# A change to a kernel

A Trainium2 kernel in raw Bass. Each change is traced through the code before it is run; then its result is given, and at the end why.

## The inputs

From the reference program:

~~~python
kernel_name = 'mk_gnn_preln_d2_gnn_r8_6f7f41'
~~~

The reference program's inputs, by name, type and shape:

~~~text
x: float32 [6250, 96]
src: int32 [106250]
dst: int32 [106250]
edge_attr_4: float32 [106250, 4]
edge_weight: float32 [106250]
L0_gnn_W_node: float32 [96, 96]
L0_gnn_b_node: float32 [96]
L0_gnn_g_node: float32 [96]
L0_gnn_beta_node: float32 [96]
L0_gnn_W_edge: float32 [4, 96]
L0_gnn_b_edge: float32 [96]
L0_gnn_g_edge: float32 [96]
L0_gnn_beta_edge: float32 [96]
L0_gnn_W_msg: float32 [288, 96]
L0_gnn_b_msg: float32 [96]
L0_gnn_g_msg: float32 [96]
L0_gnn_beta_msg: float32 [96]
L1_gnn_W1: float32 [96, 96]
L1_gnn_b1: float32 [96]
L1_gnn_W2: float32 [96, 96]
L1_gnn_b2: float32 [96]
~~~

## The kernel

This version passes the check below. Parts that the changes do not touch are left out, as marked.

~~~python
import numpy as np
import concourse.bass as bass
from concourse import mybir
ALU = mybir.AluOpType
ACT = mybir.ActivationFunctionType
AX = mybir.AxisListType
F32 = mybir.dt.float32
BF16 = mybir.dt.bfloat16
I32 = mybir.dt.int32
ds = bass.ds
N, D, E, DE = 6250, 96, 106250, 4
EPS = 1e-5
P = 128
TQ, QC, RC = 4, 4, 4
QE = TQ * P
NCH = -(-E // (QE * QC * RC)) * RC
NQ = NCH * QC
NT = NQ * TQ
EP = NT * P
NIT = NCH // RC
GC = RC - 1
QR = QC * RC
TR = QR * TQ
CT = QC * TQ
LASTV = E - (NQ - 1) * QE
QB = NQ // 2
NCOL = NT + TR
W = 64
# ... lines 29 to 31 left out
NB, NPART = 50, 125
HB = 5
NIB = NB // (2 * HB)
HALVES = ((0, 3), (3, HB))
# ... lines 36 to 38 left out
CREDIT = QR
def nth(n):
    return n + 1 + CREDIT
class Kernel:
    pass
def allocate(nc, k):
# ... lines 45 to 52 left out
    k.xs = sb("xs", [NPART, NB, D])
    k.nfT = sb("nfT", [P, N])
    k.aggT = sb("aggT", [P, NPAD])
    k.tables = sb("tables", [NPART, NB, 2, D])
    k.gathered = sb("gathered", [P, TR, D])
    k.src_cols = sb("src_cols", [P, NCOL], I32)
    k.src_stage = sb("src_stage", [P, TR], I32)
# ... lines 60 to 69 left out
    k.w_node = sb("w_node", [P, D])
# ... lines 71 to 77 left out
    k.b_gcn = sb("b_gcn", [NPART, 2, D])
    k.b_msg_row = sb("b_msg_row", [P, D])
    k.sq_sum = sb("sq_sum", [1, D])
    k.dinv = sb("dinv", [NPART, NB])
    k.rstd = sb("rstd", [NPART, NB])
    k.shift = sb("shift", [NPART, NB])
    k.stats = sb("stats", [NPART, NB, 6])
    k.small = sb("small", [NPART, 4, NB])
    k.deg = sb("deg", [NPART, 3, NB])
    k.edge_stats = sb("edge_stats", [D, NQ, 6])
    k.node_stats = sb("node_stats", [D, 2 * NIB * 2, 6])
# ... lines 89 to 92 left out
    ring = k.gathered[:, :, :].rearrange("p t d -> p (t d)")
    hT_at = TR * D - 2 * HB * NPART
    k.hT = ring[:, hT_at:].rearrange("p (a b c) -> p a b c", a=2, b=HB)
    k.h = ring[0:NPART, hT_at - 2 * HB * D:hT_at].rearrange("p (a b c) -> p a b c", a=2, b=HB)
# ... lines 97 to 108 left out
    k.estack = view([2, QC * QE], BF16, KS)
    k.edgeT = view([2, QE])
    passes_at = at[0]
    k.drow = view([2, QC * QE], BF16)
    k.p2w = view([2 * QC, 2 * D], BF16)
# ... lines 114 to 120 left out
    k.p2_room = view([2, NB // XL * NS * D], BF16, NPART)
    at[0] = 0
    k.sumT = view([2, HB, NPART])
    k.nodeT = view([2, HB, NPART])
    k.mix_room = view([2, HB, D], parts=NPART)
    k.bank = [nc.alloc_psum_tensor(f"bank{i}", [P, 512], F32) for i in range(8)]
    k.gather_tab = nc.dram_tensor("gather_tab", [N, D], F32).ap()
    k.stash_tab = nc.dram_tensor("stash_tab", [P, NIT, CT * D], F32).ap()
# ... lines 129 to 137 left out
def named(nc, k, *names):
    for n in names:
        if n not in k.sems:
            k.sems[n] = nc.alloc_semaphore(n)
    return [k.sems[n] for n in names]
def linker(eng, sem):
    n = [0]
    def link(ins):
        n[0] += 1
        ins.then_inc(sem, 1)
        eng.wait_ge(sem, n[0])
    return link
COLUMNS = ("L0_gnn_b_node", "L0_gnn_g_node", "L0_gnn_beta_node", "L0_gnn_b_edge", "L0_gnn_g_edge",
           "L0_gnn_beta_edge", "L0_gnn_g_msg", "L0_gnn_beta_msg")
def col(k, name):
    i = COLUMNS.index(name)
    return k.cols[:, i:i + 1]
# ... lines 155 to 162 left out
def move_windows(nc, k, move):
    sems = named(nc, k, "move_link", "move_clipped", "move_stored")
    link_sem, clipped, stored = sems
    with nc.Block() as block:
        @block.vector
        def _(dve):
            link = linker(dve, link_sem)
            link(dve.tensor_scalar(k.rel_rows[:, :, :], k.rel_rows[:, :, :], float(-move), None, ALU.add))
            link(dve.tensor_scalar(k.rel_cols[:, :, :], k.rel_cols[:, :, :], float(-move), None, ALU.add))
            link(dve.tensor_scalar(k.base_all[:, :], k.base_all[:, :], float(move), None, ALU.add))
# ... lines 173 to 179 left out
def affine(dve, link, k, o, what):
    c = k.aff
    link(dve.reciprocal(c[:, o + 3:o + 4], c[:, o + 2:o + 3]))
    link(dve.tensor_tensor(c[:, o + 4:o + 5], c[:, o + 3:o + 4], col(k, f"L0_gnn_g_{what}"), ALU.mult))
    link(dve.tensor_tensor(c[:, o + 5:o + 6], c[:, o:o + 1], c[:, o + 4:o + 5], ALU.mult))
    link(dve.tensor_tensor(c[:, o + 5:o + 6], col(k, f"L0_gnn_beta_{what}"), c[:, o + 5:o + 6], ALU.subtract))
def layernorm_sums(dve, link, k):
    st = k.stats[:, :, :]
    m0, m1, v0, v1 = st[:, :, 1], st[:, :, 4], st[:, :, 2], st[:, :, 5]
    mean, half, var = k.small[:, 0, :], k.small[:, 1, :], k.small[:, 2, :]
    dve.tensor_tensor(mean, m0, m1, ALU.add)
    dve.tensor_tensor(var, v0, v1, ALU.add)
    link(dve.tensor_tensor(half, m0, m1, ALU.subtract))
    link(dve.scalar_tensor_tensor(half, half, 0.25, half, ALU.mult, ALU.mult))
    link(dve.scalar_tensor_tensor(var, var, 1.0 / D, half, ALU.mult, ALU.add))
# ... lines 195 to 197 left out
def tile_of(t, n):
    return t[:, ds(n, 1), :].rearrange("p a d -> p (a d)")
def half_turns(eng, step):
    with eng.Fori(0, NIB - 1) as it:
        for half in range(2):
            step(it * 2 + half, half, True)
    for half in range(2):
        step((NIB - 1) * 2 + half, half, False)
def normal_rows(act, k, g, half, turned, h_done):
    act.wait_ge(turned, nth(g - 2))
    for t in range(HB):
        n = g * HB + t
        ins = act.activation(k.h[:, half, t, :], tile_of(k.xs, n), ACT.Relu,
                             bias=k.shift[:, ds(n, 1)], scale=k.rstd[:, ds(n, 1)])
    ins.then_inc(h_done, 1)
def turn_rows(pe, k, bank, g, half, h_done, hT_done, turned):
    pe.wait_ge(h_done, nth(g))
    pe.wait_ge(hT_done, nth(g - 1))
    for i, (lo, hi) in enumerate(HALVES):
        for t in range(lo, hi):
            ins = pe.transpose(k.bank[bank + i][0:D, (t - lo) * NPART:(t - lo + 1) * NPART], k.h[:, half, t, :],
                               k.ident[0:NPART, 0:NPART])
    ins.then_inc(turned, 1)
def columns_out(dve, k, bank, g, half, turned, products_done, hT_done):
    dve.wait_ge(turned, nth(g))
    dve.wait_ge(products_done, nth(g - 2))
    for i, (lo, hi) in enumerate(HALVES):
        ins = dve.tensor_copy(k.hT[0:D, half, lo:hi, :].rearrange("p t n -> p (t n)"),
                              k.bank[bank + i][0:D, 0:(hi - lo) * NPART])
    ins.then_inc(hT_done, 1)
def tile_of_turn(x, g, t):
    return x[:, :, :].rearrange("p (g t) d -> p g t d", t=HB)[:, ds(g, 1), t, :].rearrange("p a d -> p (a d)")
XL = 5
SB = 4
def first_phase(nc, k, a, ring):
# ... lines 233 to 239 stand in the diff
    sems = named(nc, k, *names)
# ... lines 241 to 247 stand in the diff
    p2_stored = (p2_stored0, p2_stored1)
    x_landed = named(nc, k, *[f"x_landed{i}" for i in range(XL)])
    landed, tab_stored = (rows_landed_a, rows_landed_b), (tab_stored0, tab_stored1)
    message = MessagePass(nc, k, ring)
    stash_landed, k.stash_saved = ({c: nc.alloc_semaphore(f"stash_{name}{c}") for c in range(1, RC)}
                                   for name in ("landed", "saved"))
    NI, CI = NCH // 2, 2
    QI = CI * QC
    FW = DE * EP // P
    room = k.gathered[:, :, :].rearrange("p t d -> p (t d)")
    dst_q = room[0:QB, 0:2 * QE].bitcast(I32).rearrange("p (b e) -> p b e", b=2)
    spans = room[0:QB, 2 * QE:4 * QE].rearrange("p (b e) -> p b e", b=2)
    dst_p = room[:, 4 * QE:4 * QE + NT].bitcast(I32)
    weight_p = room[:, 4 * QE + NT:4 * QE + 2 * NT]
    span_row = k.bank[5][0:1, 0:QB]
# ... lines 263 to 265 left out
    with nc.Block() as block:
        @block.sync
        def _(sp):
# ... lines 269 to 278 left out
            early = [(k.w12[0:D, 0:D], wm[0:D, :]), (k.w12[0:D, D:2 * D], wm[D:2 * D, :]),
                     (k.w_node[0:D, :], a["L0_gnn_W_node"])]
            early += [(k.cols[:, i:i + 1], a[name].unsqueeze(1)) for i, name in enumerate(COLUMNS)]
            for dst, src in early:
                sp.dma_start(dst, src).then_inc(early_landed, 16)
            sp.dma_start(k.src_cols[:, :], a["src"]).then_inc(src_landed, 16)
# ... lines 285 to 293 left out
            late += [(k.b_gcn[:, i, :], a[name].unsqueeze(0).broadcast_to([NPART, D]))
                     for i, name in enumerate(("L1_gnn_b1", "L1_gnn_b2"))]
            for dst, src in late:
                sp.dma_start(dst, src).then_inc(weights_landed, 16)
            for i in range(NS):
                sp.wait_ge(edge_part, i + 1)
# ... lines 300 to 304 left out
            with sp.Fori(0, NIB) as it:
                for half in range(2):
                    g = it * 2 + half
                    sp.wait_ge(copied, nth(g))
                    sp.dma_start(tab[:, ds(g * HB, HB), :], k.tables[:, ds(g * HB, HB), 0, :])\
# ... lines 310 to 317 left out
            with sp.Fori(0, NI) as it:
                for c in range(CI):
                    sp.wait_ge(edge_mm, nth(it * QI + (c - 2) * QC + QC - 1))
# ... lines 321 to 325 left out
            message.sync(sp)
        @block.gpsimd
        def _(pool):
            link = linker(pool, pool_link)
            for t in (k.w12, k.w_node, k.w3, k.w3e):
# ... lines 331 to 344 left out
                link(pool.iota(k.node_of_row[r * W:(r + 1) * W, :], [[0, 1]], 0, 1, allow_small_or_imprecise_dtypes=True))
            for t in (k.ones[:, :],):
                link(pool.memset(t, 1.0))
            for t in (k.sq_sum[:, :], k.aff_lhs[:, :, :], k.aff_node[:, :], k.nfT[D:P, :]):
                link(pool.memset(t, 0.0))
            link(pool.memset(k.nfT[D:D + 1, :], 1.0))
            link(pool.memset(k.aggT[:, :], 0.0))
            pool.sem_inc(sums_cleared, 1)
            for i in range(NS - 1):
                pool.wait_ge(edge_part, i + 1)
                pool.tensor_tensor(k.w_edge[:, :], k.w_edge[:, :], k.w_edge_parts[:, i, :], ALU.subtract)\
                    .then_inc(edge_rest, 1)
                pool.tensor_tensor(k.edge_raw, k.edge_raw, k.edge_parts[:, i, :], ALU.subtract).then_inc(edge_rest, 1)
            pool.wait_ge(edge_rest, 2 * (NS - 1))
            edge_parts(k, pool.tensor_copy, NS - 1).then_inc(edge_part, 1)
# ... lines 360 to 372 stand in the diff
                pe.sem_inc(s, CREDIT)
            pe.wait_ge(consts_ready, 1)
            pe.wait_ge(span_ready, 1)
            pe.transpose(span_row, k.span[:, 0:1], k.ident[0:QB, 0:QB]).then_inc(span_turned, 1)
            pe.wait_ge(early_landed, 16 * (3 + len(COLUMNS)))
            def turn(g, half):
                turn_rows(pe, k, 0, g, half, h_done, hT_done, turned)
            def products(g, half, more):
                if more or half == 0:
                    turn(g + 1, 1 - half)
                pe.wait_ge(hT_done, nth(g))
                pe.wait_ge(copied, nth(g - 1))
                for t in range(HB):
# ... lines 386 to 401 stand in the diff
                    n = it * QI + q
                    if q % QC == 0:
                        pe.wait_ge(landed[q // QC], it * 16 + 16)
                    pe.wait_ge(edge_act, nth(n - SB))
                    pe.matmul(k.bank[q % SB][0:D, :], k.w_edge_stack[:, :],
                              k.estack[:, q // QC, (q % QC) * QE:(q % QC + 1) * QE], start=True, stop=True)\
                      .then_inc(edge_mm, 1)
            pe.wait_ge(shift_ready, 1)
            pe.matmul(k.bank[2][:, 0:D], k.aff_lhs[:, 0, :], k.w3[0:D, :], start=True, stop=True).then_inc(shift_done, 1)
            pe.wait_ge(w3e_ready, 1)
            pe.wait_ge(flag_done, 1)
            pe.wait_ge(nf_done, nth(2 * NIB - 1))
            message.tensor(pe)
        @block.scalar
        def _(act):
            for s in (h_done, copied):
                act.sem_inc(s, CREDIT)
            act.wait_ge(edge_landed, 32)
            edge_parts(k, act.copy, 0).then_inc(edge_part, 1)
            act.wait_ge(var_ready, 1)
            act.wait_ge(consts_ready, 1)
            act.activation(k.small[:, 3, :], k.small[:, 2, :], ACT.Sqrt, bias=k.eps[0:NPART, :]).then_inc(root_done, 1)
            act.wait_ge(norm_ready, 1)
            def copy_out(g, half, more):
                if more:
                    normal_rows(act, k, g + 2, half, turned, h_done)
                act.wait_ge(w12_done, nth(g))
                for b in range(-(-HB // 2)):
                    tiles = min(2, HB - 2 * b)
                    ins = act.copy(k.tables[:, ds(g * HB + 2 * b, tiles), :, :].rearrange("p a s d -> p (a s d)"),
                                   k.bank[2 + b][0:NPART, 0:tiles * 2 * D])
                ins.then_inc(copied, 1)
            for half in range(2):
                normal_rows(act, k, half, half, turned, h_done)
            half_turns(act, copy_out)
            act.wait_ge(copied, nth(2 * NIB - 1))
            act.wait_ge(parts_stored, 16 * NS)
            for i in range(XL):
                if i >= 2:
                    act.wait_ge(p2_stored[i % 2], 16 * (i // 2))
                for s, at in enumerate((0, 2, 1)):
# ... lines 443 to 446 left out
            act.sem_inc(edge_act, CREDIT)
            with act.Fori(0, NI) as it:
                for q in range(QI):
# ... lines 450 to 452 left out
                    act.activation(edge_buffer(k, q), k.bank[q % SB][0:D, :], ACT.Relu,
                                   bias=col(k, "L0_gnn_b_edge")).then_inc(edge_act, 1)
# ... lines 455 to 457 left out
            message.scalar(act)
        @block.vector
        def _(dve):
            link = linker(dve, dve_link)
            message.credit(dve)
            dve.memset(k.hT[D:P, :, :, :], 0.0).then_inc(hT_done, CREDIT)
            dve.wait_ge(dst_landed, 48)
            link(dve.tensor_copy(k.rel_rows[:, :, :], dst_q))
            link(dve.tensor_reduce(k.base_q[:, :], k.rel_rows[:, :, :], AX.X, ALU.min))
            dve.sem_inc(base_ready, 1)
            link(dve.tensor_tensor(k.rel_rows[:, :, :], k.rel_rows[:, :, :],
                                   k.base_q[:, :].unsqueeze(2).broadcast_to([QB, 2, QE]), ALU.subtract))
            link(dve.scalar_tensor_tensor(spans, k.rel_rows[:, :, :], FAR / 2, k.rel_rows[:, :, :], ALU.is_lt, ALU.mult))
            link(dve.tensor_reduce(k.span[:, 0:1], spans, AX.XY, ALU.max))
            dve.sem_inc(span_ready, 1)
            for b in range(NB):
                if b % XB == 0:
                    dve.wait_ge(x_landed[b // XB], 16)
                ins = dve.bn_stats(k.stats[:, b, :], k.xs[:, b, :])
            link(ins)
            layernorm_sums(dve, link, k)
            dve.sem_inc(var_ready, 1)
# ... lines 480 to 505 stand in the diff
                    dve.wait_ge(p2_part, NS * i + s + 1)
                    dve.tensor_tensor(rest, rest, p2_piece(k, i % 2)[:, :, at, :], ALU.subtract).then_inc(p2_rest, 1)
            dve.wait_ge(base_back, 16)
            dve.wait_ge(cols_ready, 2)
            link(dve.tensor_tensor(k.rel_cols[:, :, :], k.rel_cols[:, :, :],
                                   k.base_all[:, :].unsqueeze(2).broadcast_to([P, NQ, TQ]), ALU.subtract))
            clip_windows(dve, link, k, clipped)
            dve.wait_ge(span_turned, 1)
            link(dve.tensor_reduce(k.span[0:1, 1:2], span_row, AX.X, ALU.max))
            link(dve.tensor_scalar(k.flag[:, :], k.span[0:1, 1:2], float(W), None, ALU.is_ge))
            dve.sem_inc(flag_done, 1)
            dve.wait_ge(parts_stored, 16 * NS)
            link(dve.memset(k.edgeT[D:P, :, :], 0.0))
            link(dve.memset(k.edgeT[D:D + 1, :, :], 1.0))
            dve.sem_inc(edge_stat, CREDIT)
            with dve.Fori(0, NI) as it:
                for q in range(QI):
                    n = it * QI + q
                    dve.wait_ge(edge_act, nth(n))
                    dve.bn_stats(tile_of(k.edge_stats, n), edge_buffer(k, q)).then_inc(edge_stat, 1)
            dve.wait_ge(edge_stat, nth(NQ - 1))
            link(dve.bn_stats(k.edge_stats[:, NQ - 1, :], edge_buffer(k, NQ - 1)[:, 0:LASTV]))
# ... lines 528 to 532 left out
            dve.wait_ge(sums_cleared, 1)
# ... lines 534 to 538 left out
            link(dve.tensor_tensor(k.w3e[D:D + 1, :], k.bank[2][D:D + 1, 0:D], k.b_msg_row[D:D + 1, :], ALU.add))
            dve.sem_inc(w3e_ready, 1)
            message.vector(dve)
    end_phase(nc, sems + x_landed + message.sems)
def load_stack(sp, k, room, chunk):
    return sp.dma_start(k.estack[:, room, :], k.edge_tab[:, ds(chunk * QC * QE, QC * QE)].unsqueeze(0)
                        .broadcast_to([NS, NS * DE, QC * QE]))
# ... lines 546 to 552 left out
def gather_tiles(pool, k, c, landed):
    for t in range(c * CT, (c + 1) * CT):
        pool.indirect_dma_start(k.gathered[:, t, :], None, k.gather_tab,
                                bass.IndirectOffsetOnAxis(ap=k.src_stage[:, t:t + 1], axis=0)).then_inc(landed[c], 16)
def stash_place(n):
    return 1 + (n - NIT) % GC
def stash_uses(c):
    return sum(stash_place(n) == c for n in range(NIT))
def stash_rows(pool, k, landed, saved, staged, turns):
    def gather(n, i):
        c = stash_place(i)
        pool.tensor_copy(k.src_stage[:, c * CT:(c + 1) * CT], k.src_cols[:, ds(n * TR, CT)]).then_inc(staged, 1)
        pool.wait_ge(staged, n + 1)
        pool.sem_inc(turns, 1)
        gather_tiles(pool, k, c, landed)
    def save(n, i, times):
        c = stash_place(i)
        pool.wait_ge(landed[c], times * (16 * CT))
        pool.sem_inc(turns, 1)
        pool.dma_start(k.stash_tab[:, ds(n, 1), :].rearrange("p a w -> p (a w)"),
                       k.gathered[:, c * CT:(c + 1) * CT, :].rearrange("p t d -> p (t d)")).then_inc(saved[c], 16)
    for i in range(GC):
        gather(i, i)
        if i >= 1:
            save(i - 1, i - 1, 1)
    with pool.Fori(1, NIT // GC) as it:
        for i in range(GC):
            pool.wait_ge(saved[stash_place(i)], it * 16)
            pool.sem_inc(turns, 1)
            gather(it * GC + i, i)
            save(it * GC + i - 1, (i - 1) % GC, it + 1 if i else it)
    for n in range(NIT - NIT % GC, NIT):
# ... lines 585 to 600 stand in the diff
    for c in range(first, RC):
        act.copy(k.src_stage[:, c * CT:(c + 1) * CT], k.src_cols[:, c * CT:(c + 1) * CT]).then_inc(staged, 1)
def stage_next(act, k, it, c, ring, staged):
    act.wait_ge(ring[c], it * (16 * CT) + 16 * CT)
    act.copy(k.src_stage[:, c * CT:(c + 1) * CT], k.src_cols[:, ds((it + 1) * TR + c * CT, CT)]).then_inc(staged, 1)
def window_base(eng, k, n):
    return eng.value_load(k.base_int[0:1, ds(n, 1)], min_val=0, max_val=N)
def turns_of_quads(eng, step):
    with eng.Fori(0, NIT - 1) as it:
        step(it, False)
    step(NIT - 1, True)
class MessagePass:
    def __init__(self, nc, k, ring):
        self.k, self.ring = k, ring
        self.sems = named(nc, k, "staged", "turns", "add_done", "edge_product", "edge_relu",
                          "onehotT_done", "onehot_done", "pre_done", "relu_done", "square_done", "seg_done", "sum_done",
                 "rows_landed0", "rows_landed1", "est_landed0", "est_landed1", "p2_landed0", "p2_landed1",
                          "reloaded")
        (self.staged, self.turns, self.add_done, self.edge_product, self.edge_relu, self.onehotT_done,
# ... lines 620 to 627 stand in the diff
            for c in range(RC):
                last = it * QR + (c - 2) * QC + QC - 1
                i = it * RC + c
                sp.wait_ge(self.edge_product, nth(last))
                load_stack(sp, k, c % 2, i).then_inc(self.est_landed[c % 2], 16)
                sp.wait_ge(self.onehotT_done, nth(last))
                sp.dma_start(k.drow[:, c % 2, :], k.rel_tab[ds(i * QC, QC), :].rearrange("q e -> (q e)")
                             .unsqueeze(0).broadcast_to([P, QC * QE])).then_inc(self.rows_landed[c % 2], 16)
                if c == 0:
                    sp.wait_ge(k.stash_saved[stash_place(0)], 16)
                    sp.wait_ge(self.add_done, nth(it * QR + QC - 1 - QR))
                    sp.dma_start(k.gathered[:, 0:CT, :].rearrange("p t d -> p (t d)"),
                                 k.stash_tab[:, ds(it, 1), :].rearrange("p a w -> p (a w)")).then_inc(self.reloaded, 16)
                if c == 1:
                    for s in range(1, RC):
                        sp.wait_ge(k.stash_saved[s], stash_uses(s) * 16)
                bases = [window_base(sp, k, it * QR + c * QC + q) for q in range(QC)]
                sp.wait_ge(self.pre_done, nth(last))
                for q in range(QC):
                    slot = (c % 2) * QC + q
                    sp.dma_start(k.p2w[0:W, slot, :], k.p2_tab[ds(bases[q], W), 0:2 * D]).then_inc(self.p2_landed[c % 2], 16)
                    sp.dma_start(k.p2w[W:P, slot, 0:D], k.p2_tab[ds(bases[q], W), 2 * D:3 * D])\
                      .then_inc(self.p2_landed[c % 2], 16)
    def tensor(self, pe):
        k, ring = self.k, self.ring
        for s in (self.edge_product, self.pre_done, self.seg_done):
            pe.sem_inc(s, CREDIT)
        def edge(it, q):
            it, q = it + q // QR, q % QR
            if q % QC == 0:
                pe.wait_ge(self.est_landed[q // QC % 2], it * (16 * RC // 2) + 16 * (q // QC // 2 + 1))
            pe.wait_ge(self.edge_relu, nth(it * QR + q - 2))
            pe.matmul(k.bank[q % 2][0:D, :], k.w_edge_stack[:, :],
                      k.estack[:, q // QC % 2, (q % QC) * QE:(q % QC + 1) * QE], start=True, stop=True)\
              .then_inc(self.edge_product, 1)
        def message(it, q):
            it, q = it + q // QR, q % QR
            n = it * QR + q
            c = q // QC
            if q % QC == 0:
                pe.wait_ge(self.p2_landed[c % 2], it * (32 * QC * RC // 2) + 32 * QC * (c // 2 + 1))
            pe.wait_ge(self.edge_relu, nth(n))
            pe.wait_ge(self.onehotT_done, nth(n))
            pe.wait_ge(self.add_done, nth(n - 2))
            slot = (c % 2) * QC + q % QC
            for j in range(TQ):
                out = k.bank[2 + q % 2][:, j * D:(j + 1) * D]
# ... lines 675 to 677 left out
                ins = pe.matmul(out, k.edgeT[:, q % 2, e], k.w3e[:, :], start=False, stop=True)
            ins.then_inc(self.pre_done, 1)
        def sums(it, q):
            n = it * QR + q
# ... lines 682 to 684 left out
            for j in range(TQ):
                pe.matmul(k.bank[4 + q % 2][0:D + 2, 0:W], k.msg[:, q % 2, j, 0:D + 2], k.onehot[:, q % 2, j, :],
                          start=(j == 0), stop=(j == TQ - 1))
            for j in range(TQ):
                ins = pe.matmul(k.bank[6 + q % 2][0:1, 0:D], k.msg[:, q % 2, j, D:D + 1],
                                k.msg_sq[:, q % 2, j, :], start=(j == 0), stop=(j == TQ - 1))
            ins.then_inc(self.seg_done, 1)
        def turn(it, last):
            for q in range(1, QR if last else QR + 1):
                if not last or q + 1 < QR:
                    edge(it, q + 1)
                message(it, q)
                sums(it, q - 1)
            if last:
                sums(it, QR - 1)
        edge(0, 0)
        edge(0, 1)
        message(0, 0)
        turns_of_quads(pe, turn)
    def stage_first(self, act):
        stage_first(act, self.k, self.staged, 1)
    def scalar(self, act):
        k, ring = self.k, self.ring
        for s in (self.edge_relu, self.relu_done, self.square_done):
            act.sem_inc(s, CREDIT)
        def edge(it, q):
            it, q = it + q // QR, q % QR
            n = it * QR + q
            act.wait_ge(self.edge_product, nth(n))
            act.wait_ge(self.pre_done, nth(n - 2))
            act.activation(k.edgeT[0:D, q % 2, :], k.bank[q % 2][0:D, :], ACT.Relu,
                           bias=col(k, "L0_gnn_b_edge")).then_inc(self.edge_relu, 1)
        def turn(it, last):
            for q in range(QR):
                n = it * QR + q
                if not last or q + 1 < QR:
                    edge(it, q + 1)
                if q % QC == 0 and q // QC >= 1:
                    stage_next(act, k, it, q // QC, ring, self.staged)
                act.wait_ge(self.add_done, nth(n))
# ... lines 725 to 731 left out
    def credit(self, dve):
        for s in (self.add_done, self.onehotT_done, self.onehot_done, self.sum_done):
            dve.sem_inc(s, CREDIT)
    def vector(self, dve):
        k, ring = self.k, self.ring
        def targets_by_node(it, q):
            it, q = it + q // QR, q % QR
            n = it * QR + q
            c = q // QC
            if q % QC == 0:
                dve.wait_ge(self.rows_landed[c % 2], it * (16 * RC // 2) + 16 * (c // 2 + 1))
            dve.wait_ge(self.pre_done, nth(n - 2))
            dve.tensor_scalar(k.onehotT[:, q % 2, :], k.drow[:, c % 2, (q % QC) * QE:(q % QC + 1) * QE],
                              k.node_of_row[:, :], None, ALU.is_equal).then_inc(self.onehotT_done, 1)
        def targets_by_edge(it, q):
            it, q = it + q // QR, q % QR
            n = it * QR + q
            dve.wait_ge(self.seg_done, nth(n - 2))
            dve.tensor_copy(k.msg[:, q % 2, :, D:D + 2], k.edge_cols[:, ds(n * TQ, TQ), :])
            dve.tensor_tensor(k.onehot[:, q % 2, :, :], k.iota[:, :].unsqueeze(1).broadcast_to([P, TQ, W]),
                              k.rel_cols[:, ds(n, 1), :].rearrange("p a j -> p (a j)").unsqueeze(2)
                              .broadcast_to([P, TQ, W]), ALU.is_equal).then_inc(self.onehot_done, 1)
        def add_sums(it, q):
            n = it * QR + q
# ... lines 756 to 758 left out
            window = k.aggT[0:D + 2, ds(base, W)]
            dve.tensor_tensor(window, window, k.bank[4 + q % 2][0:D + 2, 0:W], ALU.add)
            dve.tensor_tensor(k.sq_sum[:, :], k.sq_sum[:, :], k.bank[6 + q % 2][0:1, 0:D], ALU.add)\
               .then_inc(self.sum_done, 1)
        def add_rows(it, q):
            it, q = it + q // QR, q % QR
            n = it * QR + q
            if q == 0:
                dve.wait_ge(self.reloaded, it * 16 + 16)
            elif q % QC == 0:
                dve.wait_ge(ring[q // QC], it * (16 * CT) + 16 * CT)
            dve.wait_ge(self.pre_done, nth(n))
            dve.wait_ge(self.relu_done, nth(n - 2))
            dve.tensor_tensor(k.pre[:, q % 2, :, :], k.gathered[:, q * TQ:(q + 1) * TQ, :],
                              k.bank[2 + q % 2][:, 0:TQ * D].rearrange("p (j d) -> p j d", j=TQ), ALU.add)\
               .then_inc(self.add_done, 1)
        def turn(it, last):
            for q in range(1, QR if last else QR + 1):
                if not last or q + 1 < QR:
                    targets_by_node(it, q + 1)
                add_rows(it, q)
                if not last or q + 1 < QR:
                    targets_by_edge(it, q + 1)
                add_sums(it, q - 1)
            if last:
                add_sums(it, QR - 1)
# ... lines 785 to 790 left out
def message_pass(nc, k, ring):
    message = MessagePass(nc, k, ring)
    with nc.Block() as block:
        @block.gpsimd
        def _(pool):
            message.gpsimd(pool)
        @block.sync
        def _(sp):
            message.sync(sp)
        @block.tensor
        def _(pe):
            message.tensor(pe)
        @block.scalar
        def _(act):
            message.stage_first(act)
            message.scalar(act)
        @block.vector
        def _(dve):
            message.credit(dve)
            message.vector(dve)
    end_phase(nc, message.sems)
def gcn_pass(nc, k, ring, layer=None):
    sems = named(nc, k, "staged", "turns", "onehot_done", "seg_done", "sum_done",
                 "pick_done", "own_link")
    staged, turns, onehot_done, seg_done, sum_done, pick_done, own_link = sems
    with nc.Block() as block:
        @block.gpsimd
        def _(pool):
            gather_rows(pool, k, ring, staged, seg_done, turns, 0)
        @block.scalar
        def _(act):
            stage_first(act, k, staged, 0)
            with act.Fori(0, NIT) as it:
                for c in range(RC):
                    stage_next(act, k, it, c, ring, staged)
        @block.tensor
        def _(pe):
            pe.sem_inc(seg_done, CREDIT)
            with pe.Fori(0, NIT) as it:
                for q in range(QR):
                    n = it * QR + q
                    if q % QC == 0:
                        pe.wait_ge(ring[q // QC], it * (16 * CT) + 16 * CT)
                    pe.wait_ge(onehot_done, nth(n))
                    pe.wait_ge(sum_done, nth(n - 2))
                    for j in range(TQ):
                        ins = pe.matmul(k.bank[q % 2][0:D, 0:W], k.gathered[:, q * TQ + j, :], k.onehot[:, q % 2, j, :],
                                        start=(j == 0), stop=(j == TQ - 1))
                    ins.then_inc(seg_done, 1)
        @block.vector
        def _(dve):
            for s in (sum_done, onehot_done, pick_done):
                dve.sem_inc(s, CREDIT)
            if layer is not None:
                link = linker(dve, own_link)
                own = k.tables[:, :, 0, :]
                link(dve.tensor_tensor(own, own, k.dinv[:, :].unsqueeze(2).broadcast_to([NPART, NB, D]), ALU.mult))
                link(dve.tensor_tensor(own, own, k.b_gcn[:, layer, :].unsqueeze(1).broadcast_to([NPART, NB, D]), ALU.add))
            def weights(it, q):
                n = it * QR + q
                dve.wait_ge(seg_done, nth(n - 2))
                hot = k.onehot[:, q % 2, :, :]
                dve.tensor_tensor(hot, k.iota[:, :].unsqueeze(1).broadcast_to([P, TQ, W]),
                                  k.rel_cols[:, ds(n, 1), :].rearrange("p a j -> p (a j)").unsqueeze(2)
                                  .broadcast_to([P, TQ, W]), ALU.is_equal).then_inc(pick_done, 1)
                dve.wait_ge(pick_done, nth(n))
                dve.tensor_tensor(hot, hot, k.edge_cols[:, ds(n * TQ, TQ), 1:2].broadcast_to([P, TQ, W]), ALU.mult)\
                   .then_inc(onehot_done, 1)
            def add_sums(it, q):
                n = it * QR + q
# ... lines 861 to 863 left out
                window = k.aggT[0:D, ds(base, W)]
                dve.tensor_tensor(window, window, k.bank[q % 2][0:D, 0:W], ALU.add).then_inc(sum_done, 1)
            with dve.Fori(0, NIT) as it:
                weights(it, 0)
                for q in range(QR):
                    if q + 1 < QR:
# ... lines 870 to 872 left out
def restart_ring(nc, ring):
    nc.all_engine_barrier()
    nc.gpsimd.dma_reset(range(ring[0].num, ring[-1].num + 1))
    for s in ring:
        nc.gpsimd.sem_clear(s)
    nc.all_engine_barrier()
def further_windows(nc, k, ring, run):
    wide = nc.values_load(k.flag[0:1, 0:1], min_val=0, max_val=1)
    with nc.If(wide > 0):
        with nc.Fori(1, ROUNDS):
            restart_ring(nc, ring)
            move_windows(nc, k, W)
            run(nc, k, ring)
        move_windows(nc, k, -W * (ROUNDS - 1))
def copy_sums(act, k, g, half, read, copied):
    by_tile = k.aggT[:, 0:N].rearrange("k (p b) -> k b p", b=NB)
    act.wait_ge(read, nth(g - 2))
    act.copy(k.sumT[:, half, :, :], by_tile[:, ds(g * HB, HB), :]).then_inc(copied, 1)
def clear_sums(pool, k, copied, cleared):
    pool.wait_ge(copied, nth(2 * NIB - 1))
    pool.memset(k.aggT[0:D, :], 0.0).then_inc(cleared, 1)
    pool.wait_ge(cleared, 1)
def between_phase(nc, k):
# ... lines 896 to 901 left out
    with nc.Block() as block:
# ... lines 903 to 906 left out
        def _(pe):
            pe.matmul(k.bank[0][0:D, 0:1], k.sq_sum[0:1, :], k.ones[0:1, 0:1], start=True, stop=True)\
              .then_inc(square_turned, 1)
            pe.wait_ge(maps_ready, 1)
            for i in range(2):
                ins = pe.matmul(k.bank[1][:, i * D:(i + 1) * D], k.aff_lhs[:, i, :], k.ident[0:D, 0:D],
                                start=True, stop=True)
            ins.then_inc(maps_done, 1)
            pe.sem_inc(sum_product, CREDIT)
            pe.wait_ge(maps_ready, 2)
            with pe.Fori(0, NIB) as it:
                for half in range(2):
# ... lines 919 to 922 left out
                    for t in range(HB):
                        out = k.bank[2 + half][0:NPART, t * (D + 1):(t + 1) * (D + 1)]
                        pe.matmul(out, k.sumT[:, half, t, :], k.aff_msg[:, :], start=True, stop=False)
                        ins = pe.matmul(out, k.nodeT[:, half, t, :], k.aff_node[:, :], start=False, stop=True)
                    ins.then_inc(sum_product, 1)
            table.credit_tensor(pe)
            def step(g, half, more):
                if more or half == 0:
# ... lines 931 to 933 left out
            half_turns(pe, step)
        @block.scalar
        def _(act):
            act.sem_inc(node_copied, CREDIT)
            act.sem_inc(sum_copied, CREDIT)
            act.wait_ge(var_ready, 1)
            for o in (8, 16):
                ins = act.activation(c[:, o + 2:o + 3], c[:, o + 1:o + 2], ACT.Sqrt, bias=k.eps[0:D, :])
            ins.then_inc(root_done, 1)
            with act.Fori(0, NIB) as it:
                for half in range(2):
                    g = it * 2 + half
                    copy_sums(act, k, g, half, sum_product, sum_copied)
                    act.copy(k.nodeT[:, half, :, :].rearrange("p t n -> p (t n)"),
                             k.nfT[:, ds(g * HB * NPART, HB * NPART)]).then_inc(node_copied, 1)
            act.wait_ge(deg_ready, 1)
            act.activation(k.deg[:, 1, :], k.deg[:, 0, :], ACT.Sqrt)
            act.activation(k.small[:, 3, :], k.small[:, 2, :], ACT.Sqrt, bias=k.eps[0:NPART, :]).then_inc(deg_root, 1)
            act.wait_ge(norm_ready, 1)
            act.sem_inc(table.h_done, CREDIT)
            with act.Fori(0, NIB) as it:
                for half in range(2):
                    normal_rows(act, k, it * 2 + half, half, table.turned, table.h_done)
        @block.vector
        def _(dve):
            link = linker(dve, link_sem)
            dve.bn_aggr(c[:, 8:10], k.node_stats[:, :, :].rearrange("p a b -> p (a b)"))
            link(dve.tensor_reduce(c[:, 16:17], k.aggT[0:D, 0:N], AX.X, ALU.add))
# ... lines 962 to 964 left out
            link(dve.scalar_tensor_tensor(c[:, 17:18], k.bank[0][0:D, 0:1], 1.0 / E, c[:, 22:23], ALU.mult, ALU.subtract))
# ... lines 966 to 975 left out
            dve.tensor_copy(k.aff_msg[:, 0:D], k.bank[1][:, 0:D])
            dve.tensor_copy(k.aff_msg[:, D:D + 1], k.ident[:, D + 1:D + 2])
            link(dve.tensor_copy(k.aff_node[:, 0:D], k.bank[1][:, D:2 * D]))
            dve.sem_inc(maps_ready, 1)
            dve.sem_inc(added, CREDIT)
            with dve.Fori(0, NIB) as it:
                for half in range(2):
                    g = it * 2 + half
                    dve.wait_ge(sum_product, nth(g))
                    got = k.bank[2 + half][0:NPART, 0:HB * (D + 1)].rearrange("p (t d) -> p t d", t=HB)
# ... lines 986 to 988 left out
                    dve.tensor_tensor(xt, xt, got[:, :, 0:D], ALU.add).then_inc(added, 1)
# ... lines 990 to 992 left out
            dve.wait_ge(added, nth(2 * NIB - 1))
# ... lines 994 to 1013 left out
class TableProduct:
    def __init__(self, nc, k, layer):
# ... lines 1016 to 1018 left out
        self.h_done, self.turned, self.hT_done, self.products_done, self.scaled, stored0, stored1 = self.sems
        self.stored = (stored0, stored1)
    def credit_tensor(self, pe):
        for s in (self.turned, self.products_done):
            pe.sem_inc(s, CREDIT)
    def credit_vector(self, dve):
        dve.sem_inc(self.scaled, CREDIT)
        dve.memset(self.k.hT[D:P, :, :, :], 0.0).then_inc(self.hT_done, CREDIT)
    def turn(self, pe, g, half):
        turn_rows(pe, self.k, 4, g, half, self.h_done, self.hT_done, self.turned)
    def products(self, pe, g, half):
        k = self.k
        pe.wait_ge(self.hT_done, nth(g))
        pe.wait_ge(self.scaled, nth(g - 2))
        for t in range(HB):
            ins = pe.matmul(k.bank[6 + half][0:NPART, t * D:(t + 1) * D], k.hT[:, half, t, :],
                            k.w_gcn[:, self.layer, :], start=True, stop=True)
        ins.then_inc(self.products_done, 1)
    def columns(self, dve, g, half):
        columns_out(dve, self.k, 4, g, half, self.turned, self.products_done, self.hT_done)
    def scale(self, dve, g, half):
        k = self.k
        dve.wait_ge(self.products_done, nth(g))
# ... lines 1042 to 1044 left out
    def sync(self, sp):
# ... lines 1046 to 1053 left out
        for s in self.stored:
            sp.wait_ge(s, NIB * 16)
def by_node(k, g):
    return k.dinv[:, ds(g * HB, HB)].unsqueeze(2).broadcast_to([NPART, HB, D])
def turn_sums(pe, k, g, half, copied, read, turned):
    pe.wait_ge(copied, nth(g))
    pe.wait_ge(read, nth(g - 2))
    for t in range(HB):
        ins = pe.transpose(k.bank[half][0:NPART, t * D:(t + 1) * D], k.sumT[0:D, half, t, :], k.ident[0:D, 0:D])
    ins.then_inc(turned, 1)
def mix_rows(dve, k, g, half, turned, spread, mixed):
    u = k.mix_room[:, half, :, :]
    dve.wait_ge(turned, nth(g))
# ... lines 1067 to 1069 left out
    dve.tensor_tensor(u, u, k.tables[:, ds(g * HB, HB), 0, :], ALU.add).then_inc(mixed, 1)
def second_table_phase(nc, k):
# ... lines 1072 to 1074 left out
    with nc.Block() as block:
# ... lines 1076 to 1079 left out
        def _(pe):
            pe.sem_inc(sum_turned, CREDIT)
# ... lines 1082 to 1093 left out
        def _(act):
            for s in (sum_copied, table.h_done):
                act.sem_inc(s, CREDIT)
            def rows(g, half):
                act.wait_ge(mixed, nth(g))
                act.wait_ge(table.turned, nth(g - 2))
# ... lines 1100 to 1110 left out
        def _(dve):
            for s in (spread, mixed):
                dve.sem_inc(s, CREDIT)
# ... lines 1114 to 1131 left out
def output_phase(nc, k, out):
# ... lines 1133 to 1136 left out
    with nc.Block() as block:
        @block.scalar
        def _(act):
            act.sem_inc(sum_copied, CREDIT)
# ... lines 1141 to 1144 left out
        def _(pe):
            pe.sem_inc(sum_turned, CREDIT)
# ... lines 1147 to 1150 left out
        def _(dve):
            for s in (spread, mixed, out_done):
                dve.sem_inc(s, CREDIT)
# ... lines 1154 to 1163 left out
        def _(sp):
            with sp.Fori(0, NIB) as it:
                for half in range(2):
                    g = it * 2 + half
                    sp.wait_ge(out_done, nth(g))
                    sp.dma_start(rows[:, ds(g * HB, HB), :], k.xs[:, ds(g * HB, HB), :]).then_inc(stored[half], 16)
            sp.wait_ge(stored0, NIB * 16)
            sp.wait_ge(stored1, NIB * 16)
def gnn_kernel(nc, a, out):
# ... lines 1173 to 1175 left out
    rings = [[nc.alloc_semaphore(f"{name}_landed{c}") for c in range(RC)] for name in ("message", "first", "second")]
# ... lines 1177 to 1208 left out
~~~

## The check

Each version is built for the chip and then run in the instruction-level simulator with its race detector on. The run must end, and the outputs must be finite and agree with the reference within bounds. A version can fail by a data race, a semaphore race, a deadlock, NaN or inf, wrong values, a read of memory that it has not written, or a refusal by the build. The simulator fills memory that was never written with NaN and refuses most reads of bytes that still belong to an earlier tile.

## Change 1, to the kernel above

~~~diff
--- before.py
+++ after.py
@@ -233,7 +233,7 @@
     names = ("cleared", "consts_ready", "sums_cleared", "pool_link", "dve_link", "dst_landed", "src_landed",
              "edge_landed", "early_landed", "weights_landed", "base_ready", "base_stored", "base_back", "span_ready",
              "span_turned", "clipped", "rel_stored", "var_ready", "root_done", "norm_ready", "h_done", "turned",
-             "hT_done", "w12_done", "products_done", "copied", "nf_done", "tab_stored0", "tab_stored1", "edge_part", "edge_rest",
+             "hT_done", "w12_done", "hT_kept", "products_done", "copied", "nf_done", "tab_stored0", "tab_stored1", "edge_part", "edge_rest",
              "parts_stored", "stack_ready", "flag_done", "rows_landed_a", "rows_landed_b", "edge_mm", "edge_act", "edge_stat",
              "edge_var", "edge_root", "shift_ready", "shift_done", "w3e_ready", "buffers_ready",
              "p2_part", "p2_rest", "p2_stored0", "p2_stored1", "cols_ready", "stash_turns", "stash_staged")
@@ -241,7 +241,7 @@
     (cleared, consts_ready, sums_cleared, pool_link, dve_link, dst_landed, src_landed,
      edge_landed, early_landed, weights_landed, base_ready, base_stored, base_back, span_ready,
      span_turned, clipped, rel_stored, var_ready, root_done, norm_ready, h_done, turned,
-     hT_done, w12_done, products_done, copied, nf_done, tab_stored0, tab_stored1, edge_part, edge_rest,
+     hT_done, w12_done, hT_kept, products_done, copied, nf_done, tab_stored0, tab_stored1, edge_part, edge_rest,
      parts_stored, stack_ready, flag_done, rows_landed_a, rows_landed_b, edge_mm, edge_act, edge_stat,
      edge_var, edge_root, shift_ready, shift_done, w3e_ready, buffers_ready,
      p2_part, p2_rest, p2_stored0, p2_stored1, cols_ready, stash_turns, stash_staged) = sems
@@ -360,13 +360,18 @@
             pool.wait_ge(src_landed, 16)
             for s in tab_stored:
                 pool.wait_ge(s, 16 * NIB)
-            pool.wait_ge(products_done, nth(2 * NIB - 1))
-            stash_rows(pool, k, stash_landed, k.stash_saved, stash_staged, stash_turns)
-            for c in range(1, RC):
+            pool.wait_ge(w12_done, nth(2 * NIB - 1))
+            pool.wait_ge(hT_kept, nth(2 * NIB - 1))
+            save_last = stash_rows(pool, k, stash_landed, k.stash_saved, stash_staged, stash_turns)
+            for c in range(1, GC):
                 pool.tensor_copy(k.src_stage[:, c * CT:(c + 1) * CT], k.src_cols[:, c * CT:(c + 1) * CT])\
                     .then_inc(message.staged, 1)
-            pool.wait_ge(message.staged, GC)
-            message.gpsimd(pool)
+            pool.wait_ge(message.staged, GC - 1)
+            def rest_of_stash():
+                save_last()
+                pool.tensor_copy(k.src_stage[:, GC * CT:TR], k.src_cols[:, GC * CT:TR]).then_inc(message.staged, 1)
+                pool.wait_ge(message.staged, GC)
+            message.gpsimd(pool, rest_of_stash)
         @block.tensor
         def _(pe):
             for s in (turned, w12_done, products_done):
@@ -386,16 +391,20 @@
                     ins = pe.matmul(k.bank[2 + t // 2][0:NPART, (t % 2) * 2 * D:(t % 2 + 1) * 2 * D],
                                     k.hT[:, half, t, :], k.w12[:, :], start=True, stop=True)
                 ins.then_inc(w12_done, 1)
-                pe.wait_ge(nf_done, nth(g - 1))
-                for i, (lo, hi) in enumerate(HALVES):
-                    ins = pe.matmul(k.bank[6 + i][0:D, 0:(hi - lo) * NPART], k.w_node[:, :],
-                                    k.hT[:, half, lo:hi, :].rearrange("p t n -> p (t n)"), start=True, stop=True)
-                ins.then_inc(products_done, 1)
             turn(0, 0)
             half_turns(pe, products)
+            pe.wait_ge(hT_kept, nth(2 * NIB - 1))
+            with pe.Fori(0, NIB) as it:
+                for half in range(2):
+                    g = it * 2 + half
+                    pe.wait_ge(nf_done, nth(g - 2))
+                    for i, (lo, hi) in enumerate(HALVES):
+                        ins = pe.matmul(k.bank[(0, 6)[half] + i][0:D, 0:(hi - lo) * NPART], k.w_node[:, :],
+                                        k.aggT[:, ds((g * HB + lo) * NPART, (hi - lo) * NPART)], start=True, stop=True)
+                    ins.then_inc(products_done, 1)
             pe.sem_inc(edge_mm, CREDIT)
             pe.wait_ge(stack_ready, 16 * NS * NS)
-            pe.wait_ge(hT_done, nth(2 * NIB - 1))
+            pe.wait_ge(nf_done, nth(2 * NIB - 1))
             pe.wait_ge(copied, nth(2 * NIB - 1))
             with pe.Fori(0, NI) as it:
                 for q in range(QI):
@@ -480,26 +489,38 @@
             dve.wait_ge(root_done, 1)
             layernorm_map(dve, link, k)
             dve.sem_inc(norm_ready, 1)
-            dve.sem_inc(nf_done, CREDIT)
+            for s in (nf_done, hT_kept):
+                dve.sem_inc(s, CREDIT)
             dve.wait_ge(early_landed, 16 * (3 + len(COLUMNS)))
             dve.wait_ge(consts_ready, 1)
-            def nodes(g, half, more):
-                if more or half == 0:
-                    columns_out(dve, k, 0, g + 1, 1 - half, turned, products_done, hT_done)
-                dve.wait_ge(products_done, nth(g))
-                for i, (lo, hi) in enumerate(HALVES):
-                    w = (hi - lo) * NPART
-                    ins = dve.tensor_scalar(k.nfT[0:D, ds((g * HB + lo) * NPART, w)], k.bank[6 + i][0:D, 0:w],
-                                            col(k, "L0_gnn_b_node"), 0.0, ALU.add, ALU.max)
-                ins.then_inc(nf_done, 1)
-                dve.wait_ge(nf_done, nth(g))
-                for i, (lo, hi) in enumerate(HALVES):
-                    dve.bn_stats(tile_of(k.node_stats, g * 2 + i),
-                                 k.nfT[0:D, ds((g * HB + lo) * NPART, (hi - lo) * NPART)])
-            columns_out(dve, k, 0, 0, 0, turned, products_done, hT_done)
+            def columns(g, half):
+                columns_out(dve, k, 0, g, half, turned, w12_done, hT_done)
+                dve.wait_ge(hT_done, nth(g))
+                dve.tensor_copy(k.aggT[0:D, ds(g * HB * NPART, HB * NPART)],
+                                k.hT[0:D, half, :, :].rearrange("p t n -> p (t n)")).then_inc(hT_kept, 1)
+            dve.wait_ge(sums_cleared, 1)
+            columns(0, 0)
             dve.wait_ge(edge_rest, 2)
             edge_parts(k, dve.tensor_copy, 1).then_inc(edge_part, 1)
-            half_turns(dve, nodes)
+            columns(1, 1)
+            with dve.Fori(1, NIB) as it:
+                for half in range(2):
+                    columns(it * 2 + half, half)
+            with dve.Fori(0, NIB) as it:
+                for half in range(2):
+                    g = it * 2 + half
+                    dve.wait_ge(products_done, nth(g))
+                    for i, (lo, hi) in enumerate(HALVES):
+                        w = (hi - lo) * NPART
+                        ins = dve.tensor_scalar(k.nfT[0:D, ds((g * HB + lo) * NPART, w)],
+                                                k.bank[(0, 6)[half] + i][0:D, 0:w],
+                                                col(k, "L0_gnn_b_node"), 0.0, ALU.add, ALU.max)
+                    ins.then_inc(nf_done, 1)
+                    dve.wait_ge(nf_done, nth(g))
+                    for i, (lo, hi) in enumerate(HALVES):
+                        dve.bn_stats(tile_of(k.node_stats, g * 2 + i),
+                                     k.nfT[0:D, ds((g * HB + lo) * NPART, (hi - lo) * NPART)])
+            link(dve.memset(k.aggT[0:D, :], 0.0))
             for i in range(XL):
                 rest = k.tables[:, i * XB:(i + 1) * XB, 1, :]
                 for s, at in ((0, 0), (1, 2)):
@@ -585,16 +606,26 @@
         pool.wait_ge(saved[stash_place(n)], n // GC * 16)
         gather(n, n)
         save(n - 1, n - 1, (n - 1) // GC + 1)
-    save(NIT - 1, NIT - 1, (NIT - 1) // GC + 1)
-    for c in range(1, RC):
+    for c in range(1, GC):
         pool.wait_ge(saved[c], stash_uses(c) * 16)
-def gather_rows(pool, k, ring, staged, used, turns, first):
-    with pool.Fori(0, NIT) as it:
+    def save_last():
+        save(NIT - 1, NIT - 1, (NIT - 1) // GC + 1)
+        pool.wait_ge(saved[GC], stash_uses(GC) * 16)
+    return save_last
+def gather_rows(pool, k, ring, staged, used, turns, first, before_last=None):
+    def chunk(it, c):
+        pool.wait_ge(staged, it * (RC - first) + c - first + 1)
+        pool.wait_ge(used, nth(it * QR + c * QC + QC - 1 - QR))
+        pool.sem_inc(turns, 1)
+        gather_tiles(pool, k, c, ring)
+    if before_last:
         for c in range(first, RC):
-            pool.wait_ge(staged, it * (RC - first) + c - first + 1)
-            pool.wait_ge(used, nth(it * QR + c * QC + QC - 1 - QR))
-            pool.sem_inc(turns, 1)
-            gather_tiles(pool, k, c, ring)
+            if c == RC - 1:
+                before_last()
+            chunk(0, c)
+    with pool.Fori(1 if before_last else 0, NIT) as it:
+        for c in range(first, RC):
+            chunk(it, c)
     for c in range(first, RC):
         pool.wait_ge(ring[c], NIT * 16 * CT)
 def stage_first(act, k, staged, first):
@@ -620,8 +651,8 @@
          self.onehot_done, self.pre_done, self.relu_done, self.square_done, self.seg_done, self.sum_done) = self.sems[0:12]
         self.rows_landed, self.est_landed, self.p2_landed = self.sems[12:14], self.sems[14:16], self.sems[16:18]
         self.reloaded = self.sems[18]
-    def gpsimd(self, pool):
-        gather_rows(pool, self.k, self.ring, self.staged, self.add_done, self.turns, 1)
+    def gpsimd(self, pool, before_last=None):
+        gather_rows(pool, self.k, self.ring, self.staged, self.add_done, self.turns, 1, before_last)
     def sync(self, sp):
         k, ring = self.k, self.ring
         with sp.Fori(0, NIT) as it:
~~~

### Trace

**Step 1, hunks in order.**
1. The first two hunks name a new semaphore, `hT_kept`.
2. Pool now waits on `w12_done` and `hT_kept` in place of `products_done`. It pre-stages chunks 1 and 2 only, and defers the last stash save and the staging of chunk 3 into `rest_of_stash`.
3. On PE the node product leaves the `products` step. It becomes a second loop reading `k.aggT`, with banks 0,1 for half 0 and 6,7 for half 1.
4. DVE copies each `hT` into `aggT`, runs the nodes in a second loop, then clears `aggT[0:D]`.
5. `stash_rows` returns `save_last`; `gather_rows` gains `before_last` and peels trip 0.
6. `MessagePass.gpsimd` passes it on.

**Step 2, constants.** 106250/8192 rounds up to 13, so NCH=52, NIT=13, NQ=208, GC=3, QR=16, CT=16, TR=64. NIB=5, so g runs 0..9. nth(n)=n+17 and CREDIT=16.

**Step 3, does `hT_kept` get its credit, and can the first loops move?** DVE runs `for s in (nf_done, hT_kept): dve.sem_inc(s, CREDIT)`. Ten copies bring it to 26 = nth(9), which PE and Pool wait for. `columns(0,0)` waits turned≥17 and w12_done≥nth(-2)=15, and PE credits w12_done with 16. For g=2, w12_done≥17 is product 0. PE's product g needs hT_done g and copied g-1, and turn g+1 needs hT_done g. Every wait points backward; the chain moves through g=9.

**Step 4, is `hT[half]` overwritten while the copy to `aggT` still reads it?** Copy g-2 is followed on DVE by columns g-1, whose `dve.wait_ge(hT_done, nth(g - 1))` waits for an instruction queued after that copy. DVE is strict FIFO, so columns g starts after the copy. The copy's own read of fresh `hT` is guarded by `dve.wait_ge(hT_done, nth(g))`.

**Step 5, who writes `aggT` first?** Pool does `link(pool.memset(k.aggT[:, :], 0.0))`, linked, then `sem_inc(sums_cleared, 1)`. DVE now has `dve.wait_ge(sums_cleared, 1)` before `columns(0, 0)`. Rows 96..127 therefore hold zero when PE contracts over 128 partitions, and rows 0..95 hold `hT` once hT_kept reaches 26. Pool's edge-part waits come after its sums_cleared, so the new DVE wait makes no cycle among the printed lines.

**Step 6, banks of the node loop.** Trip g=0 writes banks 0,1, last read by columns 9; PE waits hT_kept≥26, which follows those reads. g=1 uses 6,7; no printed first-phase code uses them earlier. g=2 waits nf_done≥17, after DVE's reads for g=0; g=9 waits nf_done for 7. The widths are 375 and 250 columns, within a bank of 512. The edge loop reuses 0..3 after `nf_done` 26 and `copied` 26, which covers the node reads of 0,1 and ACT's reads of 2,3.

**Step 7, is the clear of `aggT` safe?** The memset comes after `dve.wait_ge(products_done, nth(g))` for g=9, so every PE read has completed. It covers 0:D; rows D and D+1 were never changed from zero. The sums start from zero.

**Step 8, gathers over the ring tail.** `hT` starts at column 6144-1250=4894, `h` at 3934. Stash gathers wait w12_done 26 and hT_kept 26, so both readers of `hT` are finished. Reads of `h` precede turned, which precedes hT_done. The readers of `dst_p` and `weight_p` are left out here and are not judged.

**Step 9, operand of the moved matmul.** The moving operand now has a register offset, `ds((g * HB + lo) * NPART, ...)`. Dtype fp32 and unit step are unchanged. The printed PE code elsewhere uses static operands; the Trainium skill does not say that a register-held moving address is refused. A small build risk remains.

**Step 10, stash counts.** Places: n=0→3, 1→1, 2→2, ..., 11→2, 12→3. Uses are 4, 4, 5. After n=12 is gathered into place 3, saved[1] and saved[2] are awaited at 64. `save_last` waits landed[3]≥5·256=1280, stores, and waits saved[3]≥80. Place 3 is GC, so the constant agrees. Chunks 1 and 2 of the message use columns 16:48 of `gathered` and `src_stage`, which gather 12 does not touch.

**Step 11, does SP deadlock on the late save?** At c=1 SP waits all `stash_saved`, including saved[3]≥80. Pool reaches it after chunks 1 and 2 of trip 0, whose waits are staged≥1, ≥2 and add_done≥nth(-9)=8 and nth(-5)=12, met by credit. No cycle.

**Step 12, who increments `staged`?** Pool copies chunks 1 and 2: staged=2. It issues chunk(0,1) and chunk(0,2), then `save_last()`, the copy for chunk 3 with `.then_inc(message.staged, 1)`, and `pool.wait_ge(message.staged, GC)`, that is ≥3. ACT also increments it: `stage_next` waits `ring[c]` ≥ 256 for it=0, c=1, then copies and increments `staged`. Before the change all three Pool increments were waited for ahead of the first ring gather, so ACT's came afterwards. Can ACT's now come before Pool's third?

**Step 13, following ACT to q=4.** It runs `edge(0, 5)`, then `stage_next(act, k, it, 1, ...)`, before `add_done` for 4. edge 5 needs edge_product 5 and pre_done 3. PE's edge 5 needs est_landed[1]≥16, and SP issues `load_stack` for c=1 before its `if c == 1` wait on saved. pre_done 3 needs chunk 0's windows and sums and, through edge 4 ahead of it on PE, the same est_landed[1]≥16. Chunk 0 rows come from `reloaded`, gated by saved[3]≥16, met since save 0. So SP's wait for saved[3]≥80 does not hold ACT back. What is left is ring[1]≥256, which follows Pool's chunk(0,1) issue, ahead of `save_last`.

**Step 14, consequence.** ACT's increment and Pool's third copy are unordered. From 2, ACT's may bring staged to 3, so Pool's `wait_ge(staged, GC)` and chunk(0,3)'s staged≥3 pass without Pool's own copy of columns 48:64 being complete. The wait would then not keep the gather from stale or half-written indices. As GpSimd's cores are not held by program order, this wait is there to protect that read. Even when the stash finishes long before ACT arrives, no printed wait orders ACT's increment after Pool's wait.

**Step 15, weighing.** The node rearrangement closes. Its residual doubt is the register-addressed PE operand. The finding is the two producers of `staged` around value 3; a semaphore check meets it at that wait, ahead of any memory damage. The forecast is a semaphore race.

Verdict before the run: it fails with a semaphore race (chance of passing: 20 in 100).

### Result

The version failed with a semaphore race.

~~~text
SemaphoreRace: Pool (I-1278) waits for semaphore $170 staged >= 3, which can be met by Activation (I-3107) (incremented it to 3) and also by Pool (I-1275) (incremented it to 4): on hardware the wait may pass after either.
~~~

## Trying a fix

Steps 12 to 14 found this: Pool's I-1278 is `pool.wait_ge(message.staged, GC)`, ACT's I-3107 raised `staged` to 3, and Pool's late copy I-1275 raised it to 4. The late copy needs its own count, and every later `staged` wait must drop one.

~~~diff
--- before.py
+++ after.py
@@ -370,6 +370,6 @@
             def rest_of_stash():
                 save_last()
-                pool.tensor_copy(k.src_stage[:, GC * CT:TR], k.src_cols[:, GC * CT:TR]).then_inc(message.staged, 1)
-                pool.wait_ge(message.staged, GC)
+                pool.tensor_copy(k.src_stage[:, GC * CT:TR], k.src_cols[:, GC * CT:TR]).then_inc(stash_staged, 1)
+                pool.wait_ge(stash_staged, NIT + 1)
             message.gpsimd(pool, rest_of_stash)
         @block.tensor
@@ -614,6 +614,7 @@
     return save_last
 def gather_rows(pool, k, ring, staged, used, turns, first, before_last=None):
-    def chunk(it, c):
-        pool.wait_ge(staged, it * (RC - first) + c - first + 1)
+    late = 1 if before_last else 0
+    def chunk(it, c, count):
+        pool.wait_ge(staged, count)
         pool.wait_ge(used, nth(it * QR + c * QC + QC - 1 - QR))
         pool.sem_inc(turns, 1)
@@ -623,8 +624,8 @@
             if c == RC - 1:
                 before_last()
-            chunk(0, c)
+            chunk(0, c, min(c - first + 1, RC - 1 - first))
     with pool.Fori(1 if before_last else 0, NIT) as it:
         for c in range(first, RC):
-            chunk(it, c)
+            chunk(it, c, it * (RC - first) + c - first + 1 - late)
     for c in range(first, RC):
         pool.wait_ge(ring[c], NIT * 16 * CT)
~~~

`stash_staged` stands at 13 after the stash and only Pool raises it, so 14 means the late copy. `staged` then gets two Pool increments before the first ring gather and only ACT's afterwards. Trip 0 waits 1, 2, 2; trip 1 waits 3, 4, 5. Later passes without `before_last` keep their counts. The main risk is a fault of the node rearrangement that the first one hid, such as PE's register-held operand or an unprinted reader. Chance of passing: 80 in 100.

The patched version passed the check.

The run confirms that `staged` no longer counts the late copy, and that no other fault shows in the check; the patched version was not run on a chip. The patch cures the fault and keeps the deferred save and the node rearrangement. The `staged` wait of 2 for chunk 3 in trip 0 adds nothing.

## Why change 1 failed

The rule behind the message is that an increment which a wait for at least a count did not count, and which could meet the wait in place of a counted one, must be ordered after that wait, or after the increments that the wait counted. ACT's increment was ordered after neither: it followed only the gather of chunk 1, which Pool issues before its late copy. In the earlier kernel all of Pool's staging increments, and the wait that counted them, preceded the first ring gather, so ACT could not yet have counted.

If the wait passes after ACT's increment, it does not order the gather of chunk 3 after the late copy of its indices; whether that harms a chip is not settled here. The GPSIMD page of the Trainium skill says consecutive Pool instructions are no barrier between the cores.

The trace in hindsight. The forecast of a semaphore race was right, and steps 12 to 14 decided it.

Recounted, the constants of step 2, the stash counts of step 10 and `hT_kept` reaching 26 in step 3 hold.

Step 8 left the readers of `dst_p` and `weight_p` open, and step 6 spoke of printed code only; the patched version's pass showed no fault at either. Step 9's doubt over the register-addressed PE operand is settled for the build and simulator: the failing version got through the build, and the patched version keeps that line and passes.

To carry over. When part of a one-time staging sequence is deferred past the first gathers, check whether another engine, released by those gathers, increments the same semaphore, and whether anything orders that increment after the deferred wait or after the increments which the wait counts.
